# A change to a kernel

A Trainium2 kernel in Tile. Each change is traced through the code before it is run; then its result is given, and at the end why.

## The inputs

The reference program's inputs, by name, type and shape:

~~~text
x: float32 [4, 512, 256]
ctx_768: float32 [4, 64, 192]
L0_xattn_Wq: float32 [256, 256]
L0_xattn_bq: float32 [256]
L0_xattn_Wk: float32 [192, 256]
L0_xattn_bk: float32 [256]
L0_xattn_Wv: float32 [192, 256]
L0_xattn_bv: float32 [256]
L0_xattn_Wo: float32 [256, 256]
L0_xattn_bo: float32 [256]
L0_xattn_ln_g: float32 [256]
L0_xattn_ln_b: float32 [256]
L0_xattn_W1: float32 [256, 1024]
L0_xattn_b1: float32 [1024]
L0_xattn_W2: float32 [1024, 256]
L0_xattn_b2: float32 [256]
L1_xattn_Wq1: float32 [256, 1024]
L1_xattn_Wk1: float32 [256, 1024]
L1_xattn_Wv1: float32 [256, 1024]
L1_xattn_Wo1: float32 [1024, 256]
L1_xattn_bo1: float32 [256]
L1_xattn_Wq2: float32 [256, 1024]
L1_xattn_Wk2: float32 [192, 1024]
L1_xattn_Wv2: float32 [192, 1024]
L1_xattn_Wo2: float32 [1024, 256]
L1_xattn_bo2: float32 [256]
L1_xattn_Wp: float32 [256, 2048]
L1_xattn_bp: float32 [2048]
L1_xattn_Wf: float32 [1024, 256]
L1_xattn_bf: float32 [256]
L1_xattn_g1: float32 [256]
L1_xattn_b1: float32 [256]
L1_xattn_g2: float32 [256]
L1_xattn_b2: float32 [256]
L1_xattn_g3: float32 [256]
L1_xattn_b3: float32 [256]
L2_xattn_pre_w1: float32 [192, 256]
L2_xattn_pre_w2: float32 [256, 256]
L2_xattn_norm_w: float32 [4, 256]
L2_xattn_in_proj_w: float32 [4, 1024, 256]
L2_xattn_conv_w: float32 [4, 512, 4]
L2_xattn_conv_b: float32 [4, 512]
L2_xattn_x_proj_w: float32 [4, 48, 512]
L2_xattn_dt_proj_w: float32 [4, 512, 16]
L2_xattn_dt_proj_b: float32 [4, 512]
L2_xattn_A_log: float32 [4, 512, 16]
L2_xattn_D_param: float32 [4, 512]
L2_xattn_out_proj_w: float32 [4, 256, 512]
L2_xattn_final_norm_w: float32 [256]
L3_xattn_ln1_g: float32 [256]
L3_xattn_ln1_b: float32 [256]
L3_xattn_ln2_g: float32 [256]
L3_xattn_ln2_b: float32 [256]
L3_xattn_ln3_g: float32 [256]
L3_xattn_ln3_b: float32 [256]
L3_xattn_sa_wq: float32 [256, 256]
L3_xattn_sa_bq: float32 [256]
L3_xattn_sa_wk: float32 [256, 256]
L3_xattn_sa_bk: float32 [256]
L3_xattn_sa_wv: float32 [256, 256]
L3_xattn_sa_bv: float32 [256]
L3_xattn_sa_wo: float32 [256, 256]
L3_xattn_sa_bo: float32 [256]
L3_xattn_ca_wq: float32 [256, 256]
L3_xattn_ca_bq: float32 [256]
L3_xattn_ca_wk: float32 [256, 192]
L3_xattn_ca_bk: float32 [256]
L3_xattn_ca_wv: float32 [256, 192]
L3_xattn_ca_bv: float32 [256]
L3_xattn_ca_wo: float32 [256, 256]
L3_xattn_ca_bo: float32 [256]
L3_xattn_mlp_w1: float32 [1024, 256]
L3_xattn_mlp_b1: float32 [1024]
L3_xattn_mlp_w2: float32 [256, 1024]
L3_xattn_mlp_b2: float32 [256]
~~~

## The kernel

This version passes the check below. Parts that the changes do not touch are left out, as marked.

~~~python
from contextlib import ExitStack
import concourse.bass as bass
import concourse.tile as tile
from concourse import mybir
from concourse.masks import make_identity
from concourse._compat import with_exitstack
F32 = mybir.dt.float32
AF = mybir.ActivationFunctionType
ALU = mybir.AluOpType
AX = mybir.AxisListType
PSUM = bass.MemoryType.PSUM
DRAM = bass.MemoryType.DRAM
P = 128
B = 4
T = 512
NT = B * T // P
TPB = T // P
D = 256
DC = D // P
S = 64
CP = 96
H = 16
FF = 1024
L = 4
E = 512
EC = E // P
# ... lines 27 to 40 left out
_COL = {}
# ... lines 42 to 48 left out
class Pieces:
    def __init__(self):
        self.queues = [[], [], []]
        self.front, self.prep, self.fill = self.queues
        self.norms, self.pend = [], []
        self.side, self.aside, self.busy = None, [], False
    def evict(self, norms=1):
        for ev, ps in self.pend:
            ev(ps)
        self.pend.clear()
        for _ in range(norms):
            if self.norms and next(self.norms[0], 0) == 0:
                self.norms.pop(0)
    def go_on(self, n):
        for _ in range(n):
# ... lines 64 to 66 left out
        self.psum, self.place, self.side = psum, place, side
        return self
    def work_aside(self, n=1):
        for _ in range(min(n, len(self.aside))):
            mm, ev = self.aside.pop(0)
            tag, bufs = self.place
            self.pend.append((ev, mm(self.psum.tile([P, T], F32, name="ps_side", tag=tag, bufs=bufs))))
    def work(self, n=1, fill=1):
        for _ in range(n):
            queues = self.queues if fill else self.queues[:2]
            q = next((q for q in queues if q and (q[0][2] is None or q[0][2]())), None)
            if q is None:
                return
            fill -= q is self.fill
            mm, ev, _ = q.pop(0)
            self.pend.append((ev, mm()))
    def until(self, ok):
        for _ in range(200):
# ... lines 85 to 95 left out
def kernel_body(ctx: ExitStack, tc: tile.TileContext, t: dict, out: bass.AP):
    nc = tc.nc
    keep = ctx.enter_context(tc.tile_pool(name="keep", bufs=1))
# ... lines 99 to 102 left out
    ctxT = keep.tile([CP, 2, B, 2, S], F32, name="ctxT")
# ... lines 104 to 108 left out
    def col(name, i=0, n=1):
        at = _COL[name][0] + i
        return cols[:, at : at + n]
# ... lines 112 to 141 left out
    def matmul_k(dst, pairs):
        n = len(pairs)
        for i, (a, b) in enumerate(pairs):
            nc.tensor.matmul(dst, a, b, start=(i == 0), stop=(i == n - 1))
# ... lines 146 to 155 left out
    def transposed(pool, psum, src, name, g=None, bb=None):
# ... lines 157 to 176 left out
    def cross_kv(pool, psum, Wk, Wv, hd, bk=None, bv=None):
        nch = H * hd // P
        hpc = P // hd
        Kbd = pool.tile([P, nch, B, hpc, S], F32, name="Kbd")
        Vbd = pool.tile([P, B, H // 2, 2, hd], F32, name="Vbd")
        nc.gpsimd.memset(Vbd, 0.0)
        if hd == 64:
            nc.gpsimd.memset(Kbd, 0.0)
        for m in range(nch):
            ps = psum.tile([P, T], F32, name="ps_k", tag="pt")
            matmul_k(
                ps[:, : B * S],
                [(Wk[:, c, m * P : (m + 1) * P], ctxT[:, c, :, 0, :]) for c in range(2)],
            )
            psb = ps[:, : B * S].rearrange("p (b s) -> p b s", b=B)
            if hd == 64:
                for j in range(2):
                    q = slice(j * 64, (j + 1) * 64)
                    nc.vector.tensor_copy(Kbd[q, m, :, j, :], psb[q])
            else:
                kT = pool.tile([P, B, S], F32, name="kT_c", tag="kT_c", bufs=2)
                nc.vector.tensor_scalar(kT, psb, col(bk, m), None, ALU.add)
                nc.vector.tensor_mul(
                    Kbd[:, m],
                    kT.unsqueeze(2).broadcast_to([P, B, hpc, S]),
                    col("mask", 0, 8).unsqueeze(1).unsqueeze(3).broadcast_to([P, B, hpc, S]),
                )
        for b in range(B):
            ps = psum.tile([P, 2, T], F32, name="ps_v", tag="big")
            w = H * hd
            for n0 in range(0, w, T):
                n1 = min(w, n0 + T)
                matmul_k(
                    ps[:, n0 // T, : n1 - n0],
                    [(ctxT[:, c, b].rearrange("p r s -> p (r s)"), Wv[:, c, n0:n1]) for c in range(2)],
                )
            psv = ps.rearrange("p a n -> p (a n)")[:, :w].rearrange("p (h r d) -> p h r d", r=2, d=hd)
            for r in range(2):
                q = slice(r * 64, (r + 1) * 64)
                if bv is None:
                    nc.scalar.copy(Vbd[q, b, :, r, :], psv[q, :, r, :])
                else:
                    bvv = bv.rearrange("p (h r d) -> p h r d", r=2, d=hd)
                    nc.vector.tensor_add(Vbd[q, b, :, r, :], psv[q, :, r, :], bvv[q, :, r, :])
        return Kbd, Vbd
# ... lines 222 to 270 left out
    def prefix_pass(pool, tmp, dram, store, A, far, h63, tail, to):
# ... lines 272 to 316 left out
        for l in range(L):
            more = l < L - 1
# ... lines 319 to 359 left out
            def projected(z, m0):
                def project(ps):
# ... lines 362 to 408 left out
            def sizes(m0):
                def mm(ps):
                    for m in range(m0, m0 + 2):
                        nc.tensor.matmul(
                            ps[:, (m - m0) * PT : (m - m0 + 1) * PT],
                            w_dt[:, m * P : (m + 1) * P],
                            xd[:R, :],
                            start=True,
                            stop=True,
                        )
                def ev(ps):
                    for m in range(m0, m0 + 2):
                        nc.scalar.activation(
                            dt[:, m, :],
                            ps[:, (m - m0) * PT : (m - m0 + 1) * PT],
                            AF.Identity,
                            bias=col("l2_dtb", l * EC + m),
                        )
# ... lines 427 to 465 left out
                    ys[m] = pool.tile([P, 2, PT], F32, name="py", tag="py", bufs=1)
# ... lines 467 to 483 left out
            for i in range(NB + (4 if more else 3)):
# ... lines 485 to 488 left out
                if more and 0 <= i - 2 < NB:
# ... lines 490 to 492 left out
                if more and i > NS // 2 and (i - 3) % (NS // 2) == 0:
# ... lines 494 to 500 left out
            if more:
                for _ in range(3):
                    yield
                yield from by_pe(
# ... lines 505 to 517 left out
    def norm(pool, src, b, xns, bias=None, key=None, tag="xn", lag=1):
        mv = pool.tile([P, TPB, 2], F32, name="ln_mv", tag="ln_mv", bufs=3)
        rstd = pool.tile([P, TPB], F32, name="ln_rstd", tag="ln_rstd", bufs=3)
        for j in range(TPB):
            st = pool.tile([P, 6], F32, name="ln_st", tag="ln_st", bufs=4)
            nc.vector.bn_stats(out=st, in_=src[:, b * TPB + j, :])
            nc.vector.bn_aggr(out=mv[:, j, :], in_=st)
            yield
        nc.vector.tensor_scalar(rstd, mv[:, :, 1], EPS, None, ALU.add)
        nc.gpsimd.tensor_tensor(rstd, rstd, mhalf, ALU.pow)
        for _ in range(lag):
            yield
        xn = src if tag is None else pool.tile([P, TPB, D], F32, name=tag, tag=tag)
        for j in range(TPB):
            i = b * TPB + j
            nc.vector.tensor_scalar(
                xn[:, j, :], src[:, i, :], mv[:, j, 0:1], rstd[:, j : j + 1], ALU.subtract, ALU.mult
            )
            if bias is not None:
                add_bias(src, bias, i)
            if j == TPB - 1:
                xns[b if key is None else key] = xn
            yield
    def features(pool, psum, xns, hTs, b, c, ln, tag="hT"):
        def mm():
            if c == 0:
                hTs[b, 0] = pool.tile([P, DC, T], F32, name=tag, tag=tag)
            ps = psum.tile([P, T], F32, name="ps_tr", tag="pt", bufs=2)
            for j in range(TPB):
                nc.tensor.transpose(ps[:, j * P : (j + 1) * P], xns[b][:, j, c * P : (c + 1) * P], ident)
            return ps
        def ev(ps):
            if ln is None:
                nc.vector.tensor_copy(hTs[b, 0][:, c, :], ps)
            else:
                nc.vector.tensor_scalar(
                    hTs[b, 0][:, c, :], ps, col(ln[0], c), col(ln[1], c), ALU.mult, ALU.add
                )
# ... lines 556 to 567 stand in the diff
                matmul_k(ps, [(Wq[:, k, c * P : (c + 1) * P], hTs[b, 0][:, k, :]) for k in range(DC)])
                return ps
            def ev(ps):
                if c == 0:
                    qTs[b] = [pool.tile([P, DC, T], F32, name="qT", tag="qT", bufs=2), 0]
                nc.vector.tensor_scalar(qTs[b][0][:, c, :], ps, col(bq, c), 0.25, ALU.add, ALU.mult)
                qTs[b][1] = c + 1
            return mm, ev, lambda: (b, 1) in hTs
        def queries(b):
            if ln_q is None:
                xns[b] = X[:, b * TPB : (b + 1) * TPB, :]
            todo.prep.extend(features(pool, psum, xns, hTs, b, c, ln_q) for c in range(DC))
            todo.prep.extend(project(b, c) for c in range(DC))
        def out(g, jj):
            i = 2 * g + jj
            b, j = divmod(i, TPB)
            def mm():
                ps = psum.tile([P, T], F32, name="ps_wo", tag="mi", bufs=3)
                matmul_k(ps[:, :D], [(ATs[g][:, c, jj * P : (jj + 1) * P], Wo[:, c, :]) for c in range(DC)])
                return ps
            def ev(ps):
                if ln_q is None:
                    if j == 0:
                        outs[b] = pool.tile([P, TPB, D], F32, name="out0", tag="out0", bufs=2)
                    o = outs[b][:, j, :]
                    nc.vector.tensor_add(o, ps[:, :D], bias_q)
                    nc.gpsimd.tensor_add(X[:, i, :], X[:, i, :], o)
                    add_bias(X, bias_f, i)
                else:
                    nc.vector.tensor_add(X[:, i, :], ps[:, :D], X[:, i, :])
                at["wo"] = i + 1
                if j == TPB - 1:
                    if ln_q is None:
                        xb, n0 = outs[b], 0
                        todo.norms.append(norm(pool, xb, 0, xf, key=b, tag=None))
                    else:
                        todo.norms.append(norm(pool, X, b, xf, bias_f, tag="xf"))
                    todo.prep.extend(features(pool, psum, xf, hF, b, c, ln_f, "hF") for c in range(DC))
            return mm, ev, lambda: g in ATs
        def half(b):
            todo.until(lambda: (b, 1) in hF and at["ff"] == b)
            if g_tiles is None:
                g = pool.tile([P, FF // P, T], F32, name="gT", tag="gT")
                gTs[b] = [g[:, f, :] for f in range(FF // P)]
            else:
                gTs[b] = [g.rearrange("p c (f t) -> p (c f) t", t=T)[:, f, :] for g in g_tiles for f in range(4)]
            for f in range(FF // P):
                ps = psum.tile([P, T], F32, name="ps_f", tag="mi", bufs=3)
                matmul_k(ps, [(W1[:, c, f * P : (f + 1) * P], hF[b, 0][:, c, :]) for c in range(DC)])
                nc.scalar.activation(gTs[b][f], ps, AF.Gelu, bias=col(b1, f))
                if f % 2 == 0:
                    todo.evict(2)
                    todo.work_aside()
                    todo.go_on(1)
            todo.fill.extend(second(b, j) for j in range(TPB))
        def second(b, j):
            i = b * TPB + j
            def mm():
                ps = psum.tile([P, T], F32, name="ps_w2", tag="mi", bufs=3)
                matmul_k(ps[:, :D], [(gTs[b][f][:, j * P : (j + 1) * P], W2[:, f, :]) for f in range(FF // P)])
                return ps
            def ev(ps):
                nc.vector.tensor_add(X[:, i, :], ps[:, :D], X[:, i, :])
                at["ff"] = b + (j == TPB - 1)
                if store is not None:
                    store(i, X[:, i, :])
            return mm, ev, None
        prs = {}
        def scores(i):
            b, j = divmod(i, TPB)
            todo.until(lambda: b in qTs and qTs[b][1] == DC)
            ps = psum.tile([P, 2, T], F32, name="ps_s", tag="big", bufs=1)
            for m in range(2):
                nc.tensor.matmul(
                    ps[:, m, :],
                    qTs[b][0][:, m, j * P : (j + 1) * P],
                    Kbd[:, m, b].rearrange("p h s -> p (h s)"),
# ... lines 645 to 647 left out
            sc = ps.rearrange("p a (h s) -> p (a h) s", s=S)
            nm = pool.tile([P, H], F32, name="nm", tag="nm", bufs=2)
            nc.vector.tensor_reduce(nm, sc, AX.X, ALU.max, negate=True)
            pr = prs[i] = pool.tile([P, H, S], F32, name="pr", tag="pr", bufs=3)
            nc.vector.tensor_add(pr, sc, nm.unsqueeze(2).broadcast_to([P, H, S]))
            nc.scalar.activation(pr, pr, AF.Exp)
        def divided(i):
            pr = prs[i]
            rs = pool.tile([P, H], F32, name="rs", tag="rs", bufs=2)
            nc.vector.tensor_reduce(rs, pr, AX.X, ALU.add)
            nc.vector.reciprocal(rs, rs)
            for h in (slice(0, H // 2), slice(H // 2, H)):
                nc.gpsimd.tensor_mul(pr[:, h], pr[:, h], rs[:, h].unsqueeze(2).broadcast_to([P, H // 2, S]))
        def transposes(i):
            g, jj = divmod(i, 2)
            if jj == 0:
                pTs[g] = pool.tile([P, H // 2, 2, P], F32, name="pT", tag="pT", bufs=2)
            prf = prs.pop(i).rearrange("p h s -> p (h s)")
            for a in range(2):
                pp = psum.tile([P, 4, P], F32, name="ps_pt", tag="pt", bufs=2)
# ... lines 668 to 671 left out
        def through_values(g):
            b = 2 * g // TPB
            po = psum.tile([P, 2, 2 * P], F32, name="ps_o", tag="po", bufs=1)
            pT = pTs.pop(g)
            for m in range(2):
                for k in range(4):
                    nc.tensor.matmul(
                        po[k * 32 : (k + 1) * 32, m, :],
                        Vbd[:, b, m * 4 + k].rearrange("p r d -> p (r d)"),
                        pT[:, m * 4 + k].rearrange("p j n -> p (j n)"),
                        start=True,
                        stop=True,
                    )
            todo.until(lambda: at["wo"] >= 2 * (g - 1))
            AT = ATs[g] = pool.tile([P, 2, 2 * P], F32, name="AT", tag="AT", bufs=2)
# ... lines 687 to 696 stand in the diff
                    if b >= 2:
                        half(b - 2)
                    if b < B - 1:
                        if ln_q is not None:
                            todo.norms.append(norm(pool, X, b + 1, xns, bias_q))
                        queries(b + 1)
                todo.evict(0)
                if i < NT:
                    scores(i)
                todo.work(2)
# ... lines 707 to 710 left out
                todo.evict(3)
                if i < NT:
                    divided(i)
                todo.work(2, 0)
                if i >= 3 and i % 2 == 1:
                    through_values((i - 3) // 2)
            for b in (B - 2, B - 1):
                half(b)
            todo.until(lambda: at["ff"] == B)
            while todo.aside or todo.pend:
# ... lines 721 to 727 stand in the diff
        stride = P // hpc
        spc = 2 if wide else 4
        SPG = 4 * spc
        W2 = 2 * P
        qs, ks, Vs, xns, hTs, pTs, ATs = {}, {}, {}, {}, {}, {}, {}
        todo, pv = Pieces(), []
        if side:
            side(todo.besides, psum, ("pt", 2))
        front, prep, norms = todo.front, todo.prep, todo.norms
        evict, work, until = todo.evict, todo.work, todo.until
        at = {"chunk": -1, "pv": 0, "wo": 0}
        def projected(n, m, k):
            b, g = divmod(n, G)
            name, to = (("q", qs), ("k", ks))[k]
            def mm():
                ps = psum.tile([P, T], F32, name=f"ps_{name}", tag="mi", bufs=1)
                project(ps, k, 4 * g + m, hTs[b, 0])
                return ps
            def ev(ps):
                tl = pool.tile([P, T], F32, name=f"{name}T", tag=f"{name}T", bufs=6)
                project(ps, k, 4 * g + m, None, tl)
                to[4 * n + m] = tl
            return mm, ev, lambda: (b, 1) in hTs and at["chunk"] > 4 * n + m - 6
        def value(n, j):
            b, g = divmod(n, G)
            def mm():
                ps = psum.tile([P, T], F32, name="ps_v", tag="mi", bufs=1)
                values(ps, n, j, hTs[b, 0])
                return ps
            def ev(ps):
                Vs.setdefault(n, [None, 0])
                Vs[n][0] = values(ps, n, j, None, Vs[n][0])
                Vs[n][1] = j + 1
            return mm, ev, lambda: (b, 1) in hTs and at["pv"] >= n - 1
        def projected_out(n, j):
            b, g = divmod(n, G)
            def mm():
                ps = psum.tile([P, T], F32, name="ps_wo", tag="mi", bufs=1)
                matmul_k(
                    ps[:, :D], [(ATs[4 * n + m][:, j * P : (j + 1) * P], Wo[:, 4 * g + m, :]) for m in range(4)]
                )
                return ps
            def ev(ps):
                x = X[:, b * TPB + j, :]
                nc.vector.tensor_add(x, ps[:, :D], x)
                at["wo"] = n + (j == TPB - 1)
            return mm, ev, lambda: 4 * n + 3 in ATs
        def begin(n):
            b, g = divmod(n, G)
            if g == 0:
                prep.extend(features(pool, psum, xns, hTs, b, c, ln) for c in range(DC))
            prep.extend(projected(n, 0, k) for k in range(2))
            prep.extend(value(n, j) for j in range(TPB))
            prep.extend(projected(n, m, k) for m in range(1, 4) for k in range(2))
        def combos(k):
            c, r = divmod(k, spc)
            if wide:
# ... lines 785 to 787 left out
        def scores(k):
            c = k // spc
            at["chunk"] = c
            until(lambda: c in qs and c in ks)
            for h in range(2):
                ps = psum.tile([P, 2, T], F32, name="ps_s", tag="big", bufs=2)
                for x in range(2):
                    i, j = combos(k)[2 * h + x]
                    q = slice(j * stride, (j + 1) * stride)
                    nc.tensor.matmul(ps[:, x, :], qs[c][q, i * P : (i + 1) * P], ks[c][q, :], start=True, stop=True)
                nms[k, h] = ps
        def softmaxed(k):
# ... lines 800 to 803 left out
            for h in range(2):
# ... lines 805 to 807 left out
                for x in range(2):
                    y = 2 * h + x
                    pr = prs[k, y] = pool.tile([P, T], F32, name="pr", tag="pr", bufs=6)
                    nc.scalar.activation(
                        pr, ps[:, x, :], AF.Exp, bias=nm[:, x : x + 1], accum_out=rs[:, y : y + 1]
                    )
        def transposes(k, h):
            c, r = divmod(k, spc)
            hc = 2 * c + combos(k)[0][0] // 2
            for x in range(2 * h, 2 * h + 2):
                i, j = combos(k)[x]
                if (hc, j) not in pTs:
                    pTs[hc, j] = pool.tile([P, TPB, W2], F32, name="pT", tag="pT", bufs=2 * hpc)
                pr = prs.pop((k, x))
                pp = psum.tile([P, TPB, P], F32, name="ps_pt", tag="pt", bufs=2)
# ... lines 823 to 830 left out
        def through_values(n_c):
            for _ in range(min(n_c, len(pv))):
                hc, t4 = pv.pop(0)
# ... lines 834 to 838 left out
                for j in range(hpc):
                    h = m * hpc + j
                    nc.tensor.matmul(
                        ps_o[0][j * stride : (j + 1) * stride, half * W2 : (half + 1) * W2],
# ... lines 843 to 847 left out
                if t4 == TPB - 1:
                    for j in range(hpc):
                        pTs.pop((hc, j))
                    if half == 1:
                        finish(c)
        def finish(c):
            n, m = divmod(c, 4)
            if c >= 6:
                until(lambda: at["wo"] > (c - 6) // 4)
            AT = pool.tile([P, T], F32, name="AT", tag="AT", bufs=6)
            nc.scalar.copy(AT, ps_o[0])
            rs = sums.pop(c)
            def mm():
                ps = psum.tile([P, T], F32, name="ps_rs", tag="mi", bufs=1)
                for i in range(TPB):
                    for j in range(hpc):
                        nc.tensor.matmul(
                            ps[j * stride : (j + 1) * stride, i * P : (i + 1) * P],
                            rs[:, hpc * i + j : hpc * i + j + 1].broadcast_to([P, stride]),
                            ident,
                            start=True,
                            stop=True,
                        )
                return ps
            def ev(ps):
                nc.vector.tensor_mul(AT, ps, AT)
                ATs[c] = AT
            front.insert(0, (mm, ev, None))
            if m == 3:
                at["pv"] = n + 1
                front.extend(projected_out(n, j) for j in range(TPB))
        with tc.manual_schedule():
            for _ in norm(pool, X, 0, xns, bias):
                pass
            begin(0)
            K = NG * SPG
# ... lines 884 to 893 stand in the diff
                evict()
                back = k and k <= K
                if back:
                    transposes(k - 1, 0)
                todo.work_aside()
                if k < K:
                    scores(k)
                    softmaxed(k)
                if back and k % spc == 0:
                    rs = sums[k // spc - 1]
                    nc.vector.reciprocal(rs, rs)
                if wide:
                    work()
                    evict(0)
                todo.go_on(1)
                through_values(lead // 2)
                evict(0)
# ... lines 911 to 913 left out
                work()
                evict()
                if back:
                    transposes(k - 1, 1)
                todo.go_on(1)
                todo.work_aside()
                through_values(lead // 2)
                evict(0)
                work()
                if back and (wide or (k - 1) % 2 == 1):
# ... lines 924 to 929 stand in the diff
                evict()
                todo.go_on(1)
            assert todo.empty() and not pv
    def project_T(psum, dst, W, hT, scale=None, bias=None, m0=0):
        for m in range(0, dst.shape[1], 2):
            ps = psum.tile([P, 2, T], F32, name="ps_q", tag="big")
            for k in range(2):
                at = (m0 + m + k) * P
                matmul_k(ps[:, k, :], [(W[:, c, at : at + P], hT[:, c, :]) for c in range(DC)])
            if bias is None:
                affine(dst[:, m : m + 2, :], ps, scale)
            else:
                for k in range(2):
                    b_col = col(bias, m0 + m + k)
                    if scale is None:
                        nc.vector.tensor_scalar(dst[:, m + k, :], ps[:, k, :], b_col, None, ALU.add)
                    else:
                        nc.vector.tensor_scalar(dst[:, m + k, :], ps[:, k, :], b_col, scale, ALU.add, ALU.mult)
    def add_bias(x_res, bias, i):
        nc.gpsimd.tensor_add(x_res[:, i, :], x_res[:, i, :], bias)
    def layer0(X, w8, side):
        with ExitStack() as st:
            wp = st.enter_context(tc.tile_pool(name="w0", bufs=1))
            pool = st.enter_context(tc.tile_pool(name="a0", bufs=1))
            Wkv = pool.tile([P, 2, 2, D], F32, name="Wkv", tag="hF")
# ... lines 955 to 957 left out
            Wq = load_w(wp, "L0_Wq", [P, DC, D])
# ... lines 959 to 963 left out
            Wo = load_w(wp, "L0_Wo", [P, DC, D])
            W1 = load_w(w8, "L0_W1", [P, DC, FF], tag="w8")
            W2 = load_w(w8, "L0_W2", [P, FF // P, D], tag="w8")
            g_tiles = [w8.tile([P, DC, FF], F32, name="g0", tag="w8") for _ in range(2)]
            bv, bo, b2 = (row(wp, n) for n in ("l0_bv", "l0_bo", "l0_b2"))
            with tc.tile_pool(name="ps0k", bufs=2, space=PSUM) as psum:
                Kbd, Vbd = cross_kv(pool, psum, Wk, Wv, 16, "l0_bk", bv)
            with tc.tile_pool(name="ps0", bufs=1, space=PSUM) as psum:
                cross_stage(
                    X, pool, psum, Kbd, Vbd, Wq, "l0_bq", Wo, W1, "l0_b1", W2,
                    None, ("l0_g", "l0_b"), bo, b2, side=side, g_tiles=g_tiles,
                )
    def layer1(X, wp, w, ws, side, res):
        with ExitStack() as st:
            pool = st.enter_context(tc.tile_pool(name="a1s", bufs=1))
            psum = st.enter_context(tc.tile_pool(name="ps1s", bufs=1, space=PSUM))
            bo1 = row(pool, "l1_bo1")
            def project(ps, k, m, hT, to=None):
                if hT is not None:
                    W = w[("Wq1", "Wk1")[k]]
                    matmul_k(ps, [(W[:, c, m * P : (m + 1) * P], hT[:, c, :]) for c in range(DC)])
                else:
                    nc.scalar.activation(to, ps, AF.Identity, scale=1.0 if k else 0.125)
            def values(ps, n, j, hT, V=None):
                g = n % 2
                if hT is not None:
                    matmul_k(
                        ps, [(hT[:, c, j * P : (j + 1) * P], w["Wv1"][:, c, g * T : (g + 1) * T]) for c in range(DC)]
                    )
                    return None
                if j == 0:
                    V = pool.tile([P, TPB, T], F32, name="V", tag="V", bufs=2)
                affine(V[:, j, :], ps)
                return V
            def at_end():
# ... lines 999 to 1002 left out
        with ExitStack() as st:
# ... lines 1004 to 1008 left out
            pn = ws.enter_context(tc.tile_pool(name="a1n", bufs=1))
            bf, xns = row(pn, "l1_bf"), {}
# ... lines 1011 to 1013 left out
            Kbd, Vbd = cross_kv(pool, psum, w["Wk2"], w["Wv2"], 64)
            stats = ln_stats(pool, X, 0)
            for b in range(B):
                hT = ln_T(pool, psum, X, stats, b, "l1_g2", "l1_b2")
# ... lines 1018 to 1034 left out
    def gated_stage(X, pool, pn, psum, w, xns, bias, side, hT):
        hTs, gTs = {}, {}
        todo = Pieces()
        def second(b, j):
            i = b * TPB + j
            def mm():
                ps = psum.tile([P, T], F32, name="ps_w2", tag="o", bufs=2)
                matmul_k(
                    ps[:, :D], [(gTs[b][:, f, j * P : (j + 1) * P], w["Wf"][:, f, :]) for f in range(FF // P)]
                )
                return ps
            def ev(ps):
                nc.vector.tensor_add(X[:, i, :], ps[:, :D], X[:, i, :])
            return mm, ev, None
        def result(b, c):
            def mm():
                ps = psum.tile([P, T], F32, name="ps_tr", tag="pt", bufs=2)
                for j in range(TPB):
                    nc.tensor.transpose(ps[:, j * P : (j + 1) * P], X[:, b * TPB + j, c * P : (c + 1) * P], ident)
                return ps
            def ev(ps):
                if c:
                    nc.vector.tensor_copy(hT[:, c, b, :], ps)
                else:
                    nc.scalar.copy(hT[:, c, b, :], ps)
# ... lines 1060 to 1103 left out
        nc.scalar.activation(dst, src, AF.Softplus, bias=bias)
    def layer2(hT, A, far, h63, tail, X, fw, wl, late):
        with ExitStack() as st:
# ... lines 1107 to 1378 left out
            def maps(i, k):
                n, pair, s2, _ = where(i)
# ... lines 1381 to 1473 left out
            with tc.manual_schedule():
                for i in range(first, last):
# ... lines 1476 to 1478 left out
                    if 0 <= n < NU and r == 0:
                        starts.append(step(n, 1))
                    if 0 <= n < NU and r == LAG + 1:
                        starts.append(gate(n))
                    if r == PS and 0 <= n + 1 < NU:
                        starts.append(step(n + 1, 0))
                    if i in (first, first + 8) or 0 <= n < NU - 2 and r == FS:
                        active.append(front(0 if i == first else 1 if i < 0 else n + 2))
                    if (NU - B + 1) * US <= i < NU * US and r == 20:
                        active.append(tokens(n - 1 - (NU - B)))
                    if i == NU * US + 2:
                        active.append(tokens(B - 1))
# ... lines 1491 to 1524 left out
                        advance()
                    for j in (i - 3, i - 2):
                        if 0 <= j < NU * US and on_gpsimd(j) == (j == i - 3):
                            add_up(j)
                    if not closing:
                        advance()
                    if main:
                        outputs_here(i)
                    if 1 <= i + 2 < NU * US:
                        begin(i + 2)
# ... lines 1535 to 1541 stand in the diff
            Wck = load_w(wp, "L3_ck", [CP, 2, D], CP)
            Wcv = load_w(wp, "L3_cv", [CP, 2, D], CP)
            Wco = load_w(wp, "L3_co", [P, DC, D])
            W1 = load_w(wp, "L3_w1", [P, DC, FF])
            W2 = load_w(wp, "L3_w2", [P, FF // P, D])
            bv, bo, cbv, cbo, mb2 = (row(wp, n) for n in ("l3_bv", "l3_bo", "l3_cbv", "l3_cbo", "l3_mb2"))
            with tc.tile_pool(name="a3s", bufs=1) as pool, tc.tile_pool(name="ps3s", bufs=1, space=PSUM) as psum:
                V2 = [pool.tile([P, TPB, T], F32, name=f"V{i}") for i in range(2)]
                for v in V2:
                    nc.gpsimd.memset(v, 0.0)
                def project(ps, k, m, hT, to=None):
                    if hT is not None:
                        matmul_k(ps, [(wa["qk"[k]][:, c, m * P : (m + 1) * P], hT[:, c, :]) for c in range(DC)])
                    elif k == 0:
                        nc.vector.tensor_scalar(to, ps, col("l3_bq", m), 0.25, ALU.add, ALU.mult)
                    else:
                        nc.vector.tensor_scalar(to, ps, col("l3_bk", m), None, ALU.add)
                def values(ps, n, j, hT, V=None):
                    if hT is not None:
                        matmul_k(ps[:, :D], [(hT[:, c, j * P : (j + 1) * P], wa["v"][:, c, :]) for c in range(DC)])
                        return None
                    V = V2[n % 2]
                    nc.vector.tensor_add(
                        V.rearrange("p c (h r) -> p c h r", r=32)[:, j, :, :16],
                        ps[:, :D].rearrange("p (h r) -> p h r", r=16),
# ... lines 1567 to 1582 stand in the diff
    h63 = hT_pool.tile([P, L, B, EC, NS], F32, name="h63")
    tail = hT_pool.tile([P, L, B, EC, 3], F32, name="tail")
    A = hT_pool.tile([P, L, EC, NS], F32, name="A")
    Af = A.rearrange("p l c s -> p (l c s)")
    nc.scalar.activation(Af, col("l2_A", 0, L * EC * NS), AF.Exp)
    nc.vector.tensor_scalar(Af, Af, 2e-24, -1.0, ALU.max, ALU.mult)
    far = hT_pool.tile([P, B], F32, name="far")
    nc.gpsimd.memset(far, 1e26)
    class Beside:
        def __init__(self, stack):
            self.stack = stack
            self.pool = stack.enter_context(tc.tile_pool(name="pre", bufs=1))
            self.tmp = self.pool
            self.now = None
            store = hT.rearrange("p c b t -> p (c b t)")
            self.steps = prefix_pass(
                self.pool, lambda: self.tmp, predram, store, A, far, h63, tail, lambda: self.now
# ... lines 1600 to 1604 left out
        def last(self, pool, n):
            self.tmp = pool
            for _ in range(n):
                if next(self.steps, 0) == 0:
                    return
    with ExitStack() as st:
        predram = st.enter_context(tc.tile_pool(name="prescr", bufs=2, space=DRAM))
        wp = st.enter_context(tc.tile_pool(name="w8", bufs=4))
        xp = st.enter_context(tc.tile_pool(name="X1", bufs=1))
        X = xp.tile([P, NT, D], F32, name="X")
        side = Beside(st.enter_context(ExitStack()))
        layer0(X, wp, side)
        w = {n: load_l1(wp, n) for n in ("Wq1", "Wk1", "Wv1", "Wo1")}
        layer1(X, wp, w, st, side, hT)
    with ExitStack() as st:
        xp = st.enter_context(tc.tile_pool(name="X3", bufs=1))
        X = xp.tile([P, NT, D], F32, name="X")
        fw = row(xp, "l2_fw")
        wl = st.enter_context(tc.tile_pool(name="w2", bufs=1))
        wa = {}
        def late():
            wa["q"] = load_w(wl, "L3_q", [P, DC, 512], tag="inx")
            ko = wl.tile([P, 2, 1024], F32, name="w_ko", tag="dg")
            wa["v"] = load_w(wl, "L3_v", [P, DC, D], tag="dD", bufs=2)
            for k, n in enumerate("ko"):
# ... lines 1630 to 1636 stand in the diff
        return v.reshape(-1, P).T
    def heads(w):
        o = np.zeros(w.shape[:-1] + (H, 32), np.float32)
        o[..., :16] = w.reshape(w.shape[:-1] + (H, 16))
        return o.reshape(w.shape[:-1] + (H * 32,))
    l0, l1, l2, l3 = ({k[9:]: v for k, v in a.items() if k.startswith(f"L{i}_xattn_")} for i in range(4))
    c = {
        "l0_bq": vec(l0["bq"]), "l0_bk": vec(l0["bk"]), "l0_g": vec(l0["ln_g"]), "l0_b": vec(l0["ln_b"]),
        "l0_b1": vec(l0["b1"]),
        "l1_g1": vec(l1["g1"]), "l1_b1": vec(l1["b1"]), "l1_g2": vec(l1["g2"]), "l1_b2": vec(l1["b2"]),
        "l1_g3": vec(l1["g3"]), "l1_b3": vec(l1["b3"]), "l1_bp": vec(l1["bp"]),
# ... lines 1648 to 1651 left out
        "l3_g1": vec(l3["ln1_g"]), "l3_b1": vec(l3["ln1_b"]), "l3_g2": vec(l3["ln2_g"]), "l3_b2": vec(l3["ln2_b"]),
        "l3_g3": vec(l3["ln3_g"]), "l3_b3": vec(l3["ln3_b"]),
        "l3_bq": vec(heads(l3["sa_bq"])), "l3_bk": vec(heads(l3["sa_bk"])),
        "l3_cbq": vec(l3["ca_bq"]), "l3_cbk": vec(l3["ca_bk"]), "l3_mb1": vec(l3["mlp_b1"]),
        "mask": np.repeat(np.eye(8, dtype=np.float32), 16, axis=0),
    }
    r = {
        "l0_bv": l0["bv"], "l0_bo": l0["bo"], "l0_b2": l0["b2"], "l1_bo1": l1["bo1"], "l1_bo2": l1["bo2"],
# ... lines 1660 to 1662 left out
    ctxT = a["ctx_768"].transpose(2, 0, 1)
    o = {
        "x": a["x"],
        "cols": np.concatenate([c[n] for n, _ in _COLS], axis=1),
        "rows": np.stack([r[n] for n in _ROWS]),
        "ctxT": np.stack([ctxT, ctxT], axis=2),
# ... lines 1669 to 1675 left out
    o.update({f"L0_{n}": l0[n] for n in ("Wq", "Wk", "Wv", "Wo", "W1", "W2")})
    o.update({f"L1_{n}": l1[n] for n in ("Wq1", "Wk1", "Wv1", "Wo1", "Wq2", "Wk2", "Wv2", "Wo2", "Wp", "Wf")})
    return {k: np.ascontiguousarray(v) for k, v in o.items()}
def kernel(**inputs):
    import numpy as np
    import concourse.bacc as bacc
    from concourse.bass_utils import run_bass_kernel_spmd
# ... lines 1683 to 1688 left out
    out = nc.dram_tensor("out_0", (B, T, D), F32, kind="ExternalOutput").ap()
# ... lines 1690 to 1693 left out
~~~

## The check

Each version is built for the chip and then run in the instruction-level simulator with its race detector on. The run must end, and the outputs must be finite and agree with the reference within bounds. A version can fail by a data race, a semaphore race, a deadlock, NaN or inf, wrong values, a read of memory that it has not written, or a refusal by the build. The simulator fills memory that was never written with NaN and refuses most reads of bytes that still belong to an earlier tile. Tile gives a tile its slot at its first write; tiles of one tag take their slots in the order in which the code first writes them, while other ready work may be reordered; a deadlock over slots is found when the kernel is built.

## Change 1, to the kernel above

~~~diff
--- before.py
+++ after.py
@@ -556,12 +556,14 @@
             if c == DC - 1:
                 hTs[b, 1] = True
         return mm, ev, lambda: b in xns
-    def cross_stage(X, pool, psum, Kbd, Vbd, Wq, bq, Wo, W1, b1, W2, ln_q, ln_f, bias_q, bias_f, store=None, side=None, g_tiles=None):
+    def cross_stage(X, pool, psum, Kbd, Vbd, Wq, bq, Wo, W1, b1, W2, ln_q, ln_f, bias_q, bias_f, store=None, side=None, g_tiles=None, begun=None):
         xns, hTs, xf, hF, qTs, pTs, ATs, outs, gTs = {}, {}, {}, {}, {}, {}, {}, {}, {}
         todo = Pieces()
         if side:
             side(todo.besides, psum, ("mi", 3))
         at = {"wo": 0, "ff": 0}
+        if begun:
+            qTs[0] = begun
         def project(b, c):
             def mm():
                 ps = psum.tile([P, T], F32, name="ps_q", tag="mi", bufs=3)
@@ -687,10 +689,11 @@
             nc.scalar.copy(AT, po)
             todo.front.extend(out(g, jj) for jj in range(2))
         with tc.manual_schedule():
-            if ln_q is not None:
-                for _ in norm(pool, X, 0, xns, bias_q):
-                    pass
-            queries(0)
+            if not begun:
+                if ln_q is not None:
+                    for _ in norm(pool, X, 0, xns, bias_q):
+                        pass
+                queries(0)
             for i in range(NT + 3):
                 b, j = divmod(i, TPB)
                 if i < NT and j == 0:
@@ -721,7 +724,7 @@
                 todo.work_aside()
                 todo.evict(0)
             assert todo.empty()
-    def self_stage(X, pool, psum, wide, project, values, Wo, ln, bias, at_end=None, side=None):
+    def self_stage(X, pool, psum, wide, project, values, Wo, ln, bias, at_end=None, side=None, follows=None, tail=None, fill=None):
         G = 2 if wide else 1
         NG = G * B
         hpc = 2 if wide else 4
@@ -884,10 +887,15 @@
             lead = 4 if wide else 2
             for k in range(K + 4):
                 n, r = divmod(k, SPG)
+                if fill and k == K - 2 * SPG:
+                    todo.fill.extend(fill(psum))
                 if k < K and r == 0:
                     if n < NG - 1:
                         begin(n + 1)
-                    elif at_end:
+                    else:
+                        if follows:
+                            norms.append(follows)
+                    if n == NG - 1 and at_end:
                         prep.append((lambda: None, lambda ps: at_end(), None))
                     if n % G == 0 and n // G < B - 1:
                         norms.append(norm(pool, X, n // G + 1, xns, bias, lag=6 if side else 1))
@@ -924,6 +932,15 @@
                     c, r1 = divmod(k - 1, spc)
                     hc = 2 * c + combos(k - 1)[0][0] // 2
                     pv.extend((hc, t4) for t4 in range(TPB))
+            if tail:
+                more = tail(psum)
+                todo.evict(0)
+                while at["wo"] < NG or more:
+                    work()
+                    if more and (more[0][2] is None or more[0][2]()):
+                        mm, ev, _ = more.pop(0)
+                        todo.pend.append((ev, mm()))
+                    evict(0)
             until(lambda: at["wo"] == NG)
             while todo.side or todo.aside or todo.pend:
                 todo.work_aside()
@@ -1535,7 +1552,7 @@
                     if not closing:
                         advance()
                 assert not active and len(banks) == 2
-    def layer3(X, wa):
+    def layer3(X, wa, wl):
         with ExitStack() as st:
             wp = st.enter_context(tc.tile_pool(name="w3", bufs=1))
             Wcq = load_w(wp, "L3_cq", [P, DC, D])
@@ -1567,16 +1584,71 @@
                         bv.rearrange("p (h r) -> p h r", r=16),
                     )
                     return V
-                self_stage(X, pool, psum, False, project, values, wa["o"], ("l3_g1", "l3_b1"), bo)
+                Kbd = hT.rearrange("p c b t -> p (c b t)").rearrange("p (m b h s) -> p m b h s", m=DC, b=B, h=8)
+                Vbd = wl.tile([P, B, H // 2, 2, 16], F32, name="Vbd", tag="inz")
+                q0 = wl.tile([P, DC, T], F32, name="qT0", tag="out")
+                nc.gpsimd.memset(Vbd, 0.0)
+                kTs, xns, hTs, qT0 = {}, {}, {}, [None, 0]
+                def blocks():
+                    mask = col("mask", 0, 8).unsqueeze(2).broadcast_to([P, 8, S])
+                    for m in range(DC):
+                        while m not in kTs:
+                            yield
+                        for b in range(B):
+                            nc.gpsimd.tensor_mul(
+                                Kbd[:, m, b], kTs[m][:, b, :].unsqueeze(1).broadcast_to([P, 8, S]), mask
+                            )
+                            yield
+                    yield from norm(pool, X, 0, xns, cbo)
+                def key(psum, m):
+                    def mm():
+                        ps = psum.tile([P, T], F32, name="ps_k", tag="mi", bufs=1)
+                        matmul_k(ps[:, : B * S], [(Wck[:, c, m * P : (m + 1) * P], ctxT[:, c, :, 0, :]) for c in range(2)])
+                        return ps
+                    def ev(ps):
+                        kT = pool.tile([P, B, S], F32, name="kT_c", tag="kT_c", bufs=1)
+                        nc.vector.tensor_scalar(kT.rearrange("p b s -> p (b s)"), ps[:, : B * S], col("l3_cbk", m), None, ALU.add)
+                        kTs[m] = kT
+                    return mm, ev, None
+                def value(psum, b):
+                    def mm():
+                        ps = psum.tile([P, T], F32, name="ps_v", tag="mi", bufs=1)
+                        matmul_k(ps[:, :D], [(ctxT[:, c, b].rearrange("p r s -> p (r s)"), Wcv[:, c, :]) for c in range(2)])
+                        return ps
+                    def ev(ps):
+                        psv = ps[:, :D].rearrange("p (h r d) -> p h r d", r=2, d=16)
+                        bvv = cbv.rearrange("p (h r d) -> p h r d", r=2, d=16)
+                        for r in range(2):
+                            q = slice(r * 64, (r + 1) * 64)
+                            nc.vector.tensor_add(Vbd[q, b, :, r, :], psv[q, :, r, :], bvv[q, :, r, :])
+                    return mm, ev, None
+                def query(psum, c):
+                    def mm():
+                        ps = psum.tile([P, T], F32, name="ps_q", tag="pt", bufs=2)
+                        matmul_k(ps, [(Wcq[:, k, c * P : (c + 1) * P], hTs[0, 0][:, k, :]) for k in range(DC)])
+                        return ps
+                    def ev(ps):
+                        qT0[0] = q0
+                        nc.vector.tensor_scalar(qT0[0][:, c, :], ps, col("l3_cbq", c), 0.25, ALU.add, ALU.mult)
+                        qT0[1] = c + 1
+                    return mm, ev, lambda: (0, 1) in hTs
+                def contexts(psum):
+                    return [key(psum, m) for m in range(DC)] + [value(psum, b) for b in range(B)]
+                def tail(psum):
+                    return [
+                        features(pool, psum, xns, hTs, 0, c, ("l3_g2", "l3_b2")) for c in range(DC)
+                    ] + [query(psum, c) for c in range(DC)]
+                self_stage(
+                    X, pool, psum, False, project, values, wa["o"], ("l3_g1", "l3_b1"), bo,
+                    follows=blocks(), tail=tail, fill=contexts,
+                )
             with tc.tile_pool(name="a3c", bufs=1) as pool:
-                with tc.tile_pool(name="ps3k", bufs=2, space=PSUM) as psum:
-                    Kbd, Vbd = cross_kv(pool, psum, Wck, Wcv, 16, "l3_cbk", cbv)
                 def store(i, x):
                     nc.sync.dma_start(out=out[i // TPB, (i % TPB) * P : (i % TPB + 1) * P, :], in_=x)
                 with tc.tile_pool(name="ps3c", bufs=1, space=PSUM) as psum:
                     cross_stage(
                         X, pool, psum, Kbd, Vbd, Wcq, "l3_cbq", Wco, W1, "l3_mb1", W2,
-                        ("l3_g2", "l3_b2"), ("l3_g3", "l3_b3"), cbo, mb2, store,
+                        ("l3_g2", "l3_b2"), ("l3_g3", "l3_b3"), cbo, mb2, store, begun=qT0,
                     )
     hT_pool = ctx.enter_context(tc.tile_pool(name="hT_pool", bufs=1))
     hT = hT_pool.tile([P, DC, B, T], F32, name="hT_res")
@@ -1630,7 +1702,7 @@
                 wa[n] = ko[:, k, :].rearrange("p (c n) -> p c n", c=(DC, 4)[k])
                 nc.sync.dma_start(out=wa[n], in_=t[f"L3_{n}"].rearrange("(c p) n -> p c n", p=P))
         layer2(hT, A, far[:, 0:1], h63, tail, X, fw, wl, late)
-        layer3(X, wa)
+        layer3(X, wa, wl)
 def _layout(a):
     import numpy as np
     def vec(v):
~~~

### Trace

1. Hunks in order.
- `cross_stage` gains `begun`, which becomes `qTs[0]`.
- With `begun`, the first `norm(pool, X, 0, xns, bias_q)` and `queries(0)` are skipped.
- `self_stage` gains `follows`, `tail`, `fill`.
- At `k == K - 2 * SPG` the fill pieces join `todo.fill`; at `n == NG - 1`, `follows` joins `norms`.
- A tail loop runs `work()` and the `more` pieces.
- `layer3` takes `wl`.
- New: `Kbd` as a view of `hT`, `Vbd` (pool `wl`, tag `inz`), `q0` (`wl`, tag `out`), `kT_c` (bufs=1), PSUM tags `mi` (bufs=1) and `pt` (bufs=2). Layer 3's `cross_kv` and `ps3k` go.
- The call passes `wl`.

2. Constants for layer 3: `wide` is False, so G=1, NG=4, spc=4, SPG=16, K=64. Fill enters at k=32 (n=2). `follows` enters at k=48 (n=3). For layer 1, the rewritten branch still appends `at_end` only at `n == NG - 1`, and `follows`, `tail`, `fill` are None, so its trace is unchanged.

3. `Kbd` shape. `hT` is [P, 2, 4, 512], 4096 elements per partition. `m=2, b=4, h=8` leaves s = 4096/64 = 64 = S. `Kbd[:, m, b]` is 512 contiguous floats, and `"p h s -> p (h s)"` merges them. All eight (m, b) blocks are written by `blocks()`, so every byte that `scores` reads is rewritten. `hT` is one tile in `hT_pool`; its layer 2 readers are traced earlier and Tile orders the overwrite behind them. Layer 3 transposes go to the pool tag `hT` through `hTs`, a different buffer.

4. Fill timing. `work()` takes `front`, then `prep`, then `fill`. In the printed non-wide loop there are two `work()` calls per k (lines 911 to 913 are left out). Per n the load: `begin` gives 2+2+4+6 = 14 pieces, `finish` gives 4 `ps_rs`, `projected_out` gives 4: 22 pieces for 32 calls. That leaves about 10 spare calls in n=2 for 6 fill pieces. At n=3 no `begin` runs, so 8 pieces meet 32 calls. All fill pieces issue before the loop ends.

5. `ps_k` and `ps_v` use `mi` with bufs=1. Each `work()` is followed by an `evict` before the next `work()`: `work(); evict()` mid-body, and the last `work()` meets the `evict()` at the top of the next k. The single bank is read out before the next first write. Both use `matmul_k`, with `start=(i == 0)`, 256 columns, within one bank.

6. `kT_c` with bufs=1. Question: can key 1's write wait on readers it blocks? Key 0's `ev` writes slot 0 on VectorE around n=2. Key 1's `ev` follows a few calls later and needs the same slot, so it waits for the release of tile 0. Tile 0's readers are the four `nc.gpsimd.tensor_mul(Kbd[:, m, b], kTs[m][:, b, :]...` for m=0. These are traced only once `follows` is in `norms`, at k=48 or later. So in program order: write kT0, write kT1, and some 16 k later the reads of kT0.

7. Follow the cycle. The stage runs under `with tc.manual_schedule():`, and the Trainium skill's "GPSIMD Engine Reference" and "PSUM — Partial Sum Buffer" pages describe the queues; the latter states VectorE and GpSimd queues are strict FIFO. Between key 1's `ev` and k=48, GpSimd work in this stage: `norm` for batch 3, appended at k=32 (`n % G == 0 and n // G < B - 1`), has `nc.gpsimd.tensor_tensor(rstd, rstd, mhalf, ALU.pow)` and four `add_bias`. Each depends on VectorE work of that norm.

8. Run n=2 by hand. `evict()` with norms=1 occurs twice per k in the printed lines. The norm yields 4 times for stats, issues the pow, yields `lag`, then 4 times with `add_bias`. With lag 1: steps 1 to 4 at k=32, 33; pow in step 5 at k=34; `add_bias` in steps 6 to 9, ending at k=36. With `side` None the lag is 1. Work calls from k=32: `begin(3)` puts `features` first in `prep`, and its condition `b in xns` is false until the norm ends at k=36. `work` tests only `q[0]`, so `prep` is blocked until then. `front` at k=32 holds little: `finish(7)` needs the `pv` entries queued after k=32's transposes (hc=15, at `(k - 1) % 2 == 1`, k=32), consumed at one per `through_values(1)`, two per k, so it lands at the end of k=34. Chunk 6 finished near k=30. So `front` and `prep` are both empty or blocked at k=32 and 33.

9. The two `work()` calls at k=32 therefore pop key 0 and key 1. Key 0's `ev` is issued mid k=32, key 1's `ev` at the top of k=33: in that `evict()`, `pend` is drained before the norm advances. By then the norm has done at most two or three stats steps. The later `bn_stats`, the `tensor_scalar(rstd, ...)` and the `xn` writes follow key 1's write on VectorE.

10. The cycle. Key 1's `tensor_scalar` waits for slot `kT_c`. The release needs the m=0 `tensor_mul`s on GpSimd. Those stand behind the pow of k=34 and the `add_bias` calls on GpSimd. The pow needs `rstd` from a VectorE instruction queued behind the stalled key 1 write. In traced order nothing advances. If the builder reordered ready work, the `tensor_mul`s need only kT0, `cols` and `hT`, and could be hoisted ahead of the pow; `manual_schedule` is not described in the Trainium skill, and the whole `Pieces` design (guards such as `at["chunk"] > 4 * n + m - 6` against bufs=6) indicates traced order is kept. `ps_k` of key 1 also holds the only `mi` bank meanwhile.

11. Remaining places. `blocks()` reads `X` batch 0 at k≥52, long after `projected_out(0, j)` near k=20; the `cbo` bias matches the removed norm. It takes 8+9 steps against about 40 `evict()` calls in k=48 to 67, so `xns[0]` is set before the tail, where `evict(0)` does not advance norms. In the tail, `work()` adds at most one `mi` piece and `more` one `pt` piece per trip; four trips give features 0, 1, then queries 0, 1, and `qT0` ends as `[q0, 2]`, satisfying `qTs[b][1] == DC`. The new `xn` tile and `hT` tag tile follow readers already traced. `Vbd` is zeroed and written as in `cross_kv`, PSUM read by VectorE only. The GpSimd operands are all SBUF. The `inz` and `out` tags of `wl` are defined in lines left out; sizes are 4 KiB each (4·8·2·16·4 and 2·512·4 bytes), and the totals cannot be formed.

12. Weighing. No data or value fault appears in the views, the tail or the skipped norm. The one fault found is the single `kT_c` slot: two writes at k=32 to 33 and the first reader at k=48, behind GpSimd work that depends on the stalled VectorE queue. It rests on traced order being kept under `manual_schedule`. The forecast is a slot deadlock reported at build.

Verdict before the run: it deadlocks (chance of passing: 27 in 100).

### Result

The version deadlocked.

~~~text
DeadlockException: Deadlock detected!
Tile kT_c_25286 (needed by I-25287, InstTensorScalarPtr from kernel.py::1610) is waiting for a slot of tag 'kT_c' (without tag= or offset=, a tile's tag is its name) of pool 'a3s' (bufs=1); all of that tag's slots are held by kT_c_25262.
Tile ps_v_25327 (needed by I-25328, InstMatmult from kernel.py::145) is waiting for a slot of tag 'mi' of pool 'ps3s' (bufs=1); all of that tag's slots are held by ps_k_25283.
If the tiles on a line above must be live at the same time, raise bufs= for their tag or give some of them another tag.
  line 1762, in kernel: with tile.TileContext(nc) as tc:
~~~

## Trying a fix

Steps 6 and 10 found it: kT_c_25286, written by I-25287, needs the only slot, held by kT_c_25262. Key 1's unread ps_k_25283 keeps `mi` from ps_v_25327 and I-25328. Both keys stay live until `blocks()` starts at k=48, so one slot cannot hold them both.

~~~diff
--- before.py
+++ after.py
@@ -1607,5 +1607,5 @@
                         return ps
                     def ev(ps):
-                        kT = pool.tile([P, B, S], F32, name="kT_c", tag="kT_c", bufs=1)
+                        kT = pool.tile([P, B, S], F32, name="kT_c", tag="kT_c", bufs=2)
                         nc.vector.tensor_scalar(kT.rearrange("p b s -> p (b s)"), ps[:, : B * S], col("l3_cbk", m), None, ALU.add)
                         kTs[m] = kT
~~~

DC is 2, so key 1 gets a slot of its own, its `ev` reads `ps_k`, and the `mi` bank passes to `ps_v`. The second slot costs 4 * 64 * 4 = 1024 bytes per partition in `a3s`. The SBUF total cannot be formed from the printed lines, and the `inz` and `out` tiles of `wl` may hide another fault. Both risks look small beside a deadlock fully explained by the slot count. Chance of passing: 88 in 100.

The patched version was refused by the build.

~~~text
ValueError: Not enough space for pool "a3s" with 106.625 kb per partition, max_allocated=0 in MemoryType.SB. There was 106.21875 kb per partition left
  Pool allocated at kernel.py:1565
  line 1763, in kernel: kernel_body(tc, t, out)
~~~

### A second try, on top of the first

The first cause is not refuted, but its patch fell short: the build stops at the size of `a3s` before it can show whether the deadlock is gone. The message gives 106.625 kb per partition asked and 106.21875 kb left, so 0.40625 kb, or 416 bytes, are missing. The patch's second `kT_c` slot costs 1024 bytes; one slot would make 105.625 kb, which fits. This repair keeps both keys live without growing a pool. `q0` is already taken from `wl` with [P, DC, T] floats, and is first written by the queries of the tail. Each key needs 256 of the 512 floats of its row `q0[:, m, :]`. `blocks()` reads both keys before it normalizes batch 0, and the queries need that norm, so their overwrite is traced after the last key read. With `kT_c` gone, `a3s` should need 104.625 kb.

~~~diff
--- before.py
+++ after.py
@@ -1607,5 +1607,5 @@
                         return ps
                     def ev(ps):
-                        kT = pool.tile([P, B, S], F32, name="kT_c", tag="kT_c", bufs=2)
+                        kT = q0[:, m, : B * S].rearrange("p (b s) -> p b s", b=B)
                         nc.vector.tensor_scalar(kT.rearrange("p b s -> p (b s)"), ps[:, : B * S], col("l3_cbk", m), None, ALU.add)
                         kTs[m] = kT
~~~

The keys lie in disjoint rows of `q0`, so key 1's write waits for no key 0 reader, and `a3s` shrinks by 2 kb to 104.625 kb. Tile orders the queries' writes behind the multiplies that read the keys. The new risk is that `q0` is first written near k=33 instead of in the tail; its `out` slot belongs to layer 2 tiles that likely have ended. Later pools or the tail may still hide a fault. Chance of passing: 87 in 100.

The patched version passed the check.

The patched version passed; it was not run on a chip. The run confirms that separate rows of `q0` hold both keys within the space left; the timing near `k=33` remains a reading that rests in part on left-out lines, as does the claim that the layer 2 tiles of the `out` tag have ended. The patch cures the fault for the check and keeps fill, tail and overlap. It gives up the late first write of `q0`, whose `out` slot is now needed earlier. By the numbers of the first try's message, freeing 416 bytes elsewhere in `a3s` would also make room for the second slot; that was not run.

## Why change 1 failed

A tile gives its slot back only after its last use, so two tiles of one tag that are live at once need two places; for such tiles the message says to raise `bufs=` or give some of them another tag. The removed call to `cross_kv` used `bufs=2` and read each `kT` at once. The first try showed a second limit: the slots of all of a pool's tags together must fit in the bytes that each partition has left. Reusing a tile that exists anyway, such as `q0`, adds no bytes.

On a chip. The build stops while the instructions are being ordered, so no program exists and nothing reaches a chip.

The trace in hindsight. Step 6 decided it, and step 10 named the held `mi` bank; the message confirms both. Step 8's counts, "`finish(7)` ... lands at the end of k=34" and "Chunk 6 finished near k=30", agree with the printed lines but also rest on left-out ones, and the message shows neither. Step 9's timing at k=32 and 33 rested on the left-out lines and is not shown by the message. The doubt that Tile might hoist the multiplies is settled: the build did not. Step 11 rightly left the totals open: the first try met the space limit, and the patched version shows that the `inz` and `out` tiles hide no fault that the check finds.

To carry over. When a tile's write and its reads are deferred separately, in a schedule that keeps the traced order, and its tag has `bufs=n`, check that at the first write of each tile at most n - 1 earlier tiles of the tag have a use still to be traced, or that a condition on the piece enforces it. If neither holds, move the reads earlier or give the tiles that are live at once places of their own, and count the pool's bytes before adding a slot.
